# A change to a kernel

A Trainium2 kernel in Tile for eight cores. Each change is traced through the code before it is run; then its result is given, and at the end why.

## The inputs

From the reference program:

~~~python
kernel_name = 'mk_xattn_ffn_d1_seqx_r8_085450'
~~~

The reference program's inputs, by name, type and shape, before any split over the cores:

~~~text
x: bfloat16 [4, 256, 256]
ctx_1024: bfloat16 [4, 256, 128]
L0_xattn_in_proj_w: bfloat16 [256, 128]
L0_xattn_conv_w: bfloat16 [256, 1, 4]
L0_xattn_conv_b: bfloat16 [256]
L0_xattn_x_proj_w: bfloat16 [40, 256]
L0_xattn_dt_proj_w: bfloat16 [256, 8]
L0_xattn_dt_proj_b: bfloat16 [256]
L0_xattn_A_log: bfloat16 [256, 16]
L0_xattn_D: bfloat16 [256]
L0_ffn_router_w: bfloat16 [64, 256]
L0_ffn_w_gate: bfloat16 [64, 128, 256]
L0_ffn_w_up: bfloat16 [64, 128, 256]
L0_ffn_w_down: bfloat16 [64, 256, 128]
~~~

## The kernel

This version passes the check below.

~~~python
import ml_dtypes
import numpy as np
import concourse.bass as bass
from concourse import mybir
from concourse.libnrt import PhysicalAddress, get_dma_mask_from_physical, logical_to_physical_core_id
ACT = mybir.ActivationFunctionType
OP = mybir.AluOpType
BF = mybir.dt.bfloat16
F32 = mybir.dt.float32
ENG = mybir.EngineType
CAP = 32
def input_shard_spec():
    ab = ("core_a", "core_b")
    return {
        "x": (ab, "hbm", None),
        "ctx_1024": (ab, None, None),
        "L0_xattn_dt_proj_w": ("hbm", None),
        "L0_xattn_dt_proj_b": ("hbm",),
        "L0_xattn_A_log": ("hbm", None),
        "L0_xattn_D": ("hbm",),
        "L0_ffn_w_gate": (("core_a", "core_b", "hbm"), None, None),
        "L0_ffn_w_up": (("core_a", "core_b", "hbm"), None, None),
        "L0_ffn_w_down": (("core_a", "core_b", "hbm"), None, None),
    }
def route(arm, rank):
    dst = logical_to_physical_core_id(arm.logical - arm.logical % 8 + rank)
    return PhysicalAddress.from_phys(dst), get_dma_mask_from_physical(int(arm) % 128, dst)
def kernel(tc, ins, outs):
    nc = tc.nc
    V, S, G, T = nc.vector, nc.scalar, nc.gpsimd, nc.tensor
    out = outs[0]
    pid = nc.vector.partition_id()
    half = pid % 2
    other = 1 - half
    bf = lambda a: np.ascontiguousarray(a, dtype=np.float32).astype(ml_dtypes.bfloat16)
    eye = np.eye(128, dtype=np.float32)
    c_exp = nc.inline_tensor(bf(np.repeat(eye, 16, axis=1)), name="c_exp")
    pp = np.arange(128)
    cc_ = np.zeros((128, 264), np.float32)
    cc_[:, 0:128] = eye
    cc_[:, 128:256] = pp[:, None] < pp[None, :]
    cc_[:, 256:264] = (pp[:, None] // 16) == np.arange(8)[None, :]
    c_cst = nc.inline_tensor(bf(cc_), name="c_cst")
    c_iot = nc.inline_tensor(bf(np.tile(np.repeat(np.arange(CAP) + 1.0, 8)[None, :], (128, 1))), name="c_iot")
    with tc.manual_schedule(
        engines={ENG.Activation, ENG.DVE, ENG.PE, ENG.Pool}
    ), tc.sbuf_pool(name="cst", bufs=1) as P, tc.sbuf_pool(name="wrk", bufs=2) as W, tc.psum_pool(
        name="ps", bufs=2
    ) as PS:
        def sb(shape, dt, name):
            return P.tile(shape, dt, name=name)
        def bank(tag, dt=F32, bufs=None):
            return PS.tile([128, 512 if dt == F32 else 1024], dt, name=tag, tag=tag, bufs=bufs)
        cst = sb([128, 264], BF, "cst")
        iot_ = sb([128, 256], BF, "iot")
        ctx = sb([128, 2, 128], BF, "ctx")
        inw = sb([128, 2, 128], BF, "inw")
        xr = sb([128, 256], BF, "xr")
        cw = sb([128, 2, 4], BF, "cw")
        cbias = sb([128, 2], BF, "cbias")
        xp = sb([40, 256], BF, "xp")
        dtw = sb([128, 8], BF, "dtw")
        dtb = sb([128, 1], BF, "dtb")
        alog = sb([128, 16], BF, "alog")
        dsk = sb([128, 1], BF, "dsk")
        E = sb([128, 2048], BF, "E")
        rw = sb([64, 256], BF, "rw")
        wgn = sb([128, 8, 256], BF, "wgn")
        wun = sb([128, 8, 256], BF, "wun")
        wdn = sb([128, 2, 8, 128], BF, "wdn")
        idn = cst[:, 0:128]
        tri = cst[:, 128:256]
        s8 = cst[:, 256:264]
        iot = iot_[:].rearrange("p (s e) -> p s e", e=8)
        zero = sb([128, 512], BF, "zero")
        V.memset(zero[:], 0.0)
        dum = PS.tile([128, 512], F32, name="dum", tag="D", bufs=1)
        def warm(n, cols=512):
            for _ in range(n):
                T.matmul(dum[:, 0:cols], zero[:, 0:128], zero[:, 0:cols], start=True, stop=True)
        scr = sb([128, 16], BF, "scr")
        V.memset(scr[:, bass.ds(half, 1)], 0.0)
        V.memset(scr[:, bass.ds(other, 1)], 0.0)
        warm(7)
        ld = nc.sync.dma_start
        ldg = nc.gpsimd.dma_start
        ldg(out=cw[:], in_=ins["L0_xattn_conv_w"].rearrange("(c p) o k -> p c (o k)", p=128))
        ldg(out=alog[:], in_=ins["L0_xattn_A_log"][:, :])
        ldg(out=cbias[:], in_=ins["L0_xattn_conv_b"].rearrange("(c p) -> p c", p=128), allow_slow_non_contiguous=True)
        ldg(out=dtb[:], in_=ins["L0_xattn_dt_proj_b"].rearrange("(p o) -> p o", o=1))
        ldg(out=dsk[:], in_=ins["L0_xattn_D"].rearrange("(p o) -> p o", o=1))
        ld(out=xr[:], in_=ins["x"][0])
        ld(out=cst[:], in_=c_cst[:])
        ld(out=ctx[:], in_=ins["ctx_1024"][0].rearrange("(c p) d -> p c d", p=128))
        ld(out=inw[:], in_=ins["L0_xattn_in_proj_w"].rearrange("(c p) d -> p c d", p=128))
        ld(out=xp[:], in_=ins["L0_xattn_x_proj_w"][:, :])
        ld(out=dtw[:], in_=ins["L0_xattn_dt_proj_w"][:, :])
        ld(out=E[:], in_=c_exp[:])
        ld(out=rw[:], in_=ins["L0_ffn_router_w"][:, :])
        ld(out=iot_[:], in_=c_iot[:])
        ld(out=wgn[:], in_=ins["L0_ffn_w_gate"].rearrange("e i h -> i e h"))
        ld(out=wun[:], in_=ins["L0_ffn_w_up"].rearrange("e i h -> i e h"))
        for c in range(2):
            ld(out=wdn[:, c], in_=ins["L0_ffn_w_down"][:, c * 128 : c * 128 + 128, :].rearrange("e p i -> p e i"))
        yg = sb([128, 2, 128], BF, "yg")
        yr = sb([128, 128], BF, "yr")
        xnb = sb([128, 256], BF, "xnb")
        xna = sb([128, 8, 256], BF, "xna")
        pcs = [sb([128, 8, 8], BF, f"pcs{c}") for c in range(2)]
        pcr = [sb([128, 8, 8], BF, f"pcr{c}") for c in range(2)]
        part = [sb([128, 8, 128], BF, f"part{c}") for c in range(2)]
        rp = [sb([128, 8, 128], BF, f"rp{c}") for c in range(2)]
        fin = sb([128, 256], BF, "fin")
        fina = sb([128, 7, 256], BF, "fina")
        eps = sb([128, 1], F32, "eps")
        G.memset(eps[:], 1e-5)
        hT = sb([128, 259], BF, "hT")
        G.memset(hT[:, 0:3], 0.0)
        NDA = 5
        dA = [sb([128, 2, 256], F32, f"dA{k}") for k in range(NDA)]
        for k in range(NDA):
            G.memset(dA[k][:, :, 0:1], 0.0)
        G.memset(fina[:], 0.0)
        with tc.collective(
            replica_groups=[list(range(8))],
            shared_outs=[yr[:], xna[:], pcr[0][:], pcr[1][:], rp[0][:], rp[1][:], fina[:]],
            sems=7,
        ) as cc:
            s_y, s_x, s_p, s_c, s_r0, s_r1, s_f = cc.sems
            def send(dst, src_of, sem, rank_of):
                for arm in tc.SwitchCoreId([ENG.Pool], n=128):
                    r = arm.logical % 8
                    to = rank_of(r)
                    if to is not None:
                        pa, mask = route(arm, to)
                        cc.remote_dma(dst(r), src_of(r), remote_sem=sem, pid=pa.pnc, routing_id=pa.rid, dma_engine_mask=mask)
            S.preload_act_table_set("natural_log_exp_and_others")
            st = sb([128, 6], F32, "zst")
            mvz = sb([128, 2], F32, "zmv")
            rsz = sb([128, 1], F32, "rsz")
            V.bn_stats(out=st[:], in_=xr[:])
            V.bn_aggr(out=mvz[:], in_=st[:])
            S.activation(rsz[:], mvz[:, 1:2], ACT.Ln, bias=eps[:])
            S.activation(rsz[:], rsz[:], ACT.Exp, scale=-0.5)
            aexp = sb([128, 16], F32, "aexp")
            S.activation(aexp[:], alog[:], ACT.Exp)
            ph = bank("T", BF)
            for c in range(2):
                T.transpose(ph[:, c * 128 : c * 128 + 128], ctx[:, c], idn)
            S.activation(hT[:, 3:259], ph[:, 0:256], ACT.Copy)
            S.preload_act_table_set("silu_and_others")
            dg = [sb([128, 4, 128], BF, f"dg{c}") for c in range(2)]
            for c in range(2):
                for k in range(4):
                    V.tensor_scalar(out=dg[c][:, k], in0=idn, scalar1=cw[:, c, k : k + 1], scalar2=None, op0=OP.mult)
            nmz = sb([128, 1], F32, "nmz")
            V.scalar_tensor_tensor(out=nmz[:], in0=mvz[:, 0:1], scalar=-1.0, in1=rsz[:], op0=OP.mult, op1=OP.mult)
            wk = sb([128, 2, 4, 128], BF, "wk")
            px = [bank("B"), bank("B")]
            for c in range(2):
                pw = bank("A")
                T.matmul(pw[:], inw[:, c], dg[c][:].rearrange("p k e -> p (k e)"), start=True, stop=True)
                V.tensor_copy(out=wk[:, c].rearrange("p k e -> p (k e)"), in_=pw[:])
            pt = bank("T", BF)
            for c in range(2):
                T.transpose(pt[:, c * 40 : c * 40 + 40], xp[:, c * 128 : c * 128 + 128], idn[0:40, 0:40])
            T.transpose(pt[0:8, 128:256], dtw[:], idn)
            dwT = sb([8, 128], BF, "dwT")
            V.tensor_copy(out=dwT[:], in_=pt[0:8, 128:256])
            rst = sb([64, 6], F32, "rst")
            rmv = sb([64, 2], F32, "rmv")
            V.bn_stats(out=rst[:], in_=rw[:])
            V.bn_aggr(out=rmv[:], in_=rst[:])
            rwc = sb([64, 256], F32, "rwc")
            V.tensor_scalar(out=rwc[:], in0=rw[:], scalar1=rmv[:, 0:1], scalar2=None, op0=OP.subtract)
            for c in range(2):
                for k in range(4):
                    T.matmul(px[c][:, 0:256], wk[:, c, k], hT[:, k : k + 256], start=k == 0, stop=k == 3)
            pm = bank("A")
            for c in range(2):
                T.matmul(pm[:, c * 128 : c * 128 + 128], xp[0:8, c * 128 : c * 128 + 128], dwT[:], start=True, stop=True)
            mT = sb([128, 2, 128], BF, "mT")
            V.tensor_copy(out=mT[:].rearrange("p c d -> p (c d)"), in_=pm[:, 0:256])
            lB = sb([128, 2, 2, 8, 16], BF, "lB")
            for j in range(2):
                V.tensor_copy(
                    out=lB[:, j],
                    in_=pt[:, 0:80].rearrange("p (c m) -> p c m", c=2)[:, :, 8 + 16 * j : 24 + 16 * j].unsqueeze(2).to_broadcast([128, 2, 8, 16]),
                )
            aneg = sb([128, 16], BF, "aneg")
            G.tensor_scalar(out=aneg[:], in0=aexp[:], scalar1=-1.0, scalar2=None, op0=OP.mult)
            EA = sb([128, 2048], BF, "EA")
            for eng, lo, hi in ((V, 0, 72), (G, 72, 128)):
                eng.tensor_tensor(
                    out=EA[:, lo * 16 : hi * 16].rearrange("p (d n) -> p d n", n=16),
                    in0=E[:, lo * 16 : hi * 16].rearrange("p (d n) -> p d n", n=16),
                    in1=aneg[:].unsqueeze(1).to_broadcast([128, hi - lo, 16]),
                    op=OP.mult,
                )
            u = sb([128, 2, 256], BF, "u")
            sz = sb([128, 256], BF, "sz")
            S.activation(sz[:], xr[:], ACT.Silu, bias=nmz[:], scale=rsz[:])
            for c in range(2):
                S.activation(u[:, c], px[c][:, 0:256], ACT.Silu, bias=cbias[:, c : c + 1])
            S.preload_act_table_set("natural_log_exp_and_others")
            um = u[:, bass.ds(half, 1), :].rearrange("p a l -> p (a l)")
            uo = sb([128, 256], BF, "uo")
            V.tensor_copy(out=uo[:], in_=um)
            um = uo[:]
            pd = bank("A")
            for c in range(2):
                T.matmul(pd[:, 0:256], mT[:, c], u[:, c], start=c == 0, stop=c == 1)
            pbc = bank("B")
            for j in range(2):
                for c in range(2):
                    T.matmul(
                        pbc[:, j * 256 : j * 256 + 256], lB[:, j, c].rearrange("p r n -> p (r n)"), u[:, c],
                        start=c == 0, stop=c == 1,
                    )
            idf = sb([128, 128], F32, "idf")
            G.tensor_copy(out=idf[:], in_=idn)
            sa = sb([128, 256], F32, "sa")
            V.tensor_scalar(out=sa[:], in0=pd[:, 0:256], scalar1=dtb[:], scalar2=30.0, op0=OP.add, op1=OP.min)
            S.activation(sa[:], sa[:], ACT.Exp)
            S.activation(sa[:], sa[:], ACT.Ln, bias=1.0)
            BC = sb([128, 2, 256], BF, "BC")
            V.tensor_copy(out=BC[:].rearrange("p j l -> p (j l)"), in_=pbc[:])
            dt = sb([128, 256], BF, "dt")
            V.scalar_tensor_tensor(out=dt[:], in0=pd[:, 0:256], scalar=dtb[:], in1=sa[:], op0=OP.add, op1=OP.max)
            dtu = sb([128, 256], BF, "dtu")
            V.tensor_tensor(out=dtu[:], in0=dt[:], in1=um, op=OP.mult)
            du = sb([128, 256], BF, "du")
            psz = bank("T", BF)
            for h in range(2):
                T.transpose(psz[:, h * 128 : h * 128 + 128], sz[:, h * 128 : h * 128 + 128], idn)
            szT = sb([128, 256], BF, "szT")
            wgT = sb([128, 2, 8, 128], BF, "wgT")
            wuT = sb([128, 2, 8, 128], BF, "wuT")
            wdT = sb([128, 8, 256], BF, "wdT")
            def tr_gu(src, dst, kc, es, eng):
                p = bank("T", BF)
                n = len(es)
                for k, e in enumerate(es):
                    T.transpose(p[:, k * 128 : k * 128 + 128], src[:, e, kc * 128 : kc * 128 + 128], idn)
                evict(dst[:, kc, es[0] : es[0] + n].rearrange("p e i -> p (e i)"), p[:, 0 : n * 128], eng)
            def tr_d(q, eng):
                p = bank("T", BF)
                for k in range(4):
                    for hc in range(2):
                        T.transpose(p[:, k * 256 + hc * 128 : k * 256 + hc * 128 + 128], wdn[:, hc, 4 * q + k], idn)
                evict(wdT[:, 4 * q : 4 * q + 4].rearrange("p e h -> p (e h)"), p[:], eng)
            def evict(dst, src, eng):
                if eng == "S":
                    S.activation(dst, src, ACT.Copy)
                else:
                    V.tensor_copy(out=dst, in_=src)
            NCH = 8
            yps = PS.tile([128, 2, 128], F32, name="yps", tag="Y", bufs=1)
            state = {}
            def front(ch):
                pa = bank("A")
                pu = bank("B")
                for w, p, d in ((EA, pa, dt), (E, pu, dtu)) if ch == 0 else ((E, pu, dtu), (EA, pa, dt)):
                    for k in range(2):
                        g = 2 * ch + k
                        T.matmul(p[:, k * 256 : k * 256 + 256], w[:, g * 128 : g * 128 + 128], d[:], start=True, stop=True)
                da = dA[ch % NDA]
                db = W.tile([128, 2, 256], BF, name="db", bufs=5)
                bb = BC[:, 0:1, :].to_broadcast([128, 2, 256])
                if ch == 0:
                    V.tensor_tensor(out=db[:], in0=pu[:].rearrange("p (k l) -> p k l", k=2), in1=bb, op=OP.mult)
                else:
                    dU = W.tile([128, 2, 256], BF, name="dU", bufs=3)
                    S.activation(dU[:].rearrange("p k l -> p (k l)"), pu[:], ACT.Copy)
                    G.tensor_tensor(out=db[:], in0=dU[:], in1=bb, op=OP.mult)
                S.activation(da[:, :, 1:256], pa[:].rearrange("p (k l) -> p k l", k=2)[:, :, 1:256], ACT.Exp)
                state[ch] = [da, db]
            def scan(ch):
                da, db = state[ch]
                st = W.tile([128, 2, 256], BF, name="st", bufs=3)
                V.tensor_tensor_scan(
                    out=st[:].rearrange("p k l -> p (k l)"), data0=da[:].rearrange("p k l -> p (k l)"),
                    data1=db[:].rearrange("p k l -> p (k l)"), initial=0.0, op0=OP.mult, op1=OP.add,
                )
                state[ch] = st
            def back(ch, eng):
                m = W.tile([128, 2, 256], BF, name="m", bufs=3)
                eng.tensor_tensor(out=m[:], in0=state[ch][:], in1=BC[:, 1:2, :].to_broadcast([128, 2, 256]), op=OP.mult)
                for k in range(2):
                    g = 2 * ch + k
                    for h in range(2):
                        T.matmul(
                            yps[:, h, 8 * g : 8 * g + 8], m[:, k, h * 128 : h * 128 + 128], s8,
                            start=False, stop=ch == NCH - 1 and k == 1, skip_group_check=True,
                        )
            front(0)
            front(1)
            G.tensor_scalar(out=du[:], in0=uo[:], scalar1=dsk[:], scalar2=None, op0=OP.mult)
            front(2)
            scan(0)
            lo, hi = [0, 1, 2, 3], [4, 5, 6, 7]
            bg = {
                1: (wgn, wgT, 0, lo), 2: (wgn, wgT, 0, hi), 3: (wgn, wgT, 1, lo),
                4: (wgn, wgT, 1, hi), 5: (wun, wuT, 0, lo), 6: (wun, wuT, 0, hi),
            }
            for ch in range(1, NCH):
                if ch + 2 < NCH:
                    front(ch + 2)
                if ch in bg:
                    tr_gu(*bg[ch], "S")
                scan(ch)
                if ch == 1:
                    for h in range(2):
                        T.matmul(yps[:, h], du[:, h * 128 : h * 128 + 128], idn, start=h == 0, stop=False, skip_group_check=True)
                if ch == 4:
                    S.activation(szT[:], psz[:, 0:256], ACT.Copy)
                if ch >= 2:
                    back(ch - 2, G if ch - 2 in (2, 6) else V)
                warm(1)
            back(NCH - 2, V)
            back(NCH - 1, V)
            V.tensor_tensor(out=yg[:], in0=yps[:], in1=szT[:].rearrange("p (h d) -> p h d", h=2), op=OP.mult)
            send(lambda r: yr[:], lambda r: yg[:, 1 - r % 2], s_y, lambda r: r ^ 1)
            cc.wait_inc(s_y, 16, acquire=[yr[:]])
            x1 = sb([128, 256], F32, "x1")
            V.tensor_tensor(
                out=x1[:, bass.ds(half * 128, 128)], in0=xr[:, bass.ds(half * 128, 128)],
                in1=yg[:, bass.ds(half, 1), :].rearrange("p a d -> p (a d)"), op=OP.add,
            )
            tr_gu(wun, wuT, 1, list(range(8)), "S")
            prw = bank("A")
            for c in range(2):
                T.transpose(prw[:, c * 64 : c * 64 + 64], rwc[:, c * 128 : c * 128 + 128], idf[0:64, 0:64])
            rwT = sb([128, 2, 64], F32, "rwT")
            V.tensor_copy(out=rwT[:].rearrange("p c e -> p (c e)"), in_=prw[:, 0:128])
            tr_d(0, "S")
            V.tensor_tensor(
                out=x1[:, bass.ds(other * 128, 128)], in0=xr[:, bass.ds(other * 128, 128)], in1=yr[:], op=OP.add
            )
            pxn = bank("A")
            for c in range(2):
                T.transpose(pxn[:, c * 128 : c * 128 + 128], x1[:, c * 128 : c * 128 + 128], idf[:])
            st2 = sb([128, 6], F32, "st2")
            mv2 = sb([128, 2], F32, "mv2")
            rs2 = sb([128, 1], F32, "rs2")
            V.bn_stats(out=st2[:], in_=x1[:])
            V.bn_aggr(out=mv2[:], in_=st2[:])
            S.activation(rs2[:], mv2[:, 1:2], ACT.Ln, bias=eps[:])
            S.activation(rs2[:], rs2[:], ACT.Exp, scale=-0.5)
            x1T = sb([128, 2, 128], F32, "x1T")
            V.tensor_copy(out=x1T[:].rearrange("p c t -> p (c t)"), in_=pxn[:, 0:256])
            warm(1, 256)
            plg = bank("B")
            for c in range(2):
                T.matmul(plg[:, 0:64], x1T[:, c], rwT[:, c], start=c == 0, stop=c == 1)
            lg = plg[:, 0:64]
            warm(1)
            V.tensor_scalar(out=xnb[:], in0=x1[:], scalar1=mv2[:, 0:1], scalar2=rs2[:], op0=OP.subtract, op1=OP.mult)
            cc.remote_dma_broadcast_einops(xna[:], xnb[:], remote_sem=s_x, repeat="R t h -> S t R h")
            m8 = sb([128, 8], F32, "m8")
            V.max(out=m8[:], in_=lg)
            rep = sb([128, 64], F32, "rep")
            V.match_replace(out=rep[:], in_to_replace=m8[:], in_values=lg, imm_value=-3.0e38)
            sel = sb([128, 64], BF, "sel")
            V.tensor_tensor(out=sel[:], in0=rep[:], in1=lg, op=OP.not_equal)
            ppos = bank("A")
            T.matmul(ppos[:, 0:64], tri, sel[:], start=True, stop=True)
            nmx = sb([128, 1], F32, "nmx")
            V.scalar_tensor_tensor(out=nmx[:], in0=m8[:, 0:1], scalar=-1.0, in1=rs2[:], op0=OP.mult, op1=OP.mult)
            V.scalar_tensor_tensor(
                out=pcs[0][:], in0=ppos[:, 0:64].rearrange("p (s e) -> p s e", e=8), scalar=1.0,
                in1=sel[:].rearrange("p (s e) -> p s e", e=8), op0=OP.add, op1=OP.mult,
            )
            cc.remote_dma_broadcast_einops(pcr[0][:], pcs[0][:], remote_sem=s_p, rearrange="R t S e -> S t R e")
            ex = sb([128, 64], F32, "ex")
            sm = sb([128, 1], F32, "sm")
            S.activation(ex[:], lg, ACT.Exp, bias=nmx[:], scale=rs2[:], accum_out=sm[:])
            S.preload_act_table_set("silu_and_others")
            V.reciprocal(out=sm[:], in_=sm[:])
            V.scalar_tensor_tensor(
                out=pcs[1][:], in0=ex[:].rearrange("p (s e) -> p s e", e=8), scalar=sm[:],
                in1=sel[:].rearrange("p (s e) -> p s e", e=8), op0=OP.mult, op1=OP.mult,
            )
            cc.remote_dma_broadcast_einops(pcr[1][:], pcs[1][:], remote_sem=s_c, rearrange="R t S e -> S t R e")
            tr_d(1, "V")
            cc.wait_inc(s_p, 16, acquire=[pcr[0][:]])
            cc.wait_inc(s_x, 16, acquire=[xna[:]])
            cc.wait_inc(s_c, 16, acquire=[pcr[1][:]])
            warm(4)
            oh = sb([128, 8, CAP, 8], BF, "oh")
            ohw = sb([128, 8, CAP, 8], BF, "ohw")
            xg = sb([128, 2, 2, 8, 4, CAP], BF, "xg")
            hm = sb([128, 2, 8, 4, CAP], BF, "hm")
            pwT = sb([128, 2, 8, 128], BF, "pwT")
            def onehot(rh):
                rs = slice(4 * rh, 4 * rh + 4)
                V.tensor_tensor(
                    out=oh[:, rs], in0=iot.unsqueeze(1).to_broadcast([128, 4, CAP, 8]),
                    in1=pcr[0][:, rs].unsqueeze(2).to_broadcast([128, 4, CAP, 8]), op=OP.is_equal,
                )
            def onehot_w(rh):
                rs = slice(4 * rh, 4 * rh + 4)
                G.tensor_tensor(
                    out=ohw[:, rs], in0=oh[:, rs], in1=pcr[1][:, rs].unsqueeze(2).to_broadcast([128, 4, CAP, 8]), op=OP.mult
                )
            def gather(r, eng):
                pg = bank("A" if r % 2 else "B")
                for kc in range(2):
                    T.matmul(
                        pg[:, kc * 256 : kc * 256 + 256], xna[:, r, kc * 128 : kc * 128 + 128], oh[:, r].rearrange("p s e -> p (s e)"),
                        start=True, stop=True,
                    )
                src = pg[:].rearrange("p (k s e) -> p k e s", k=2, e=8)
                dst = xg[:, :, r // 4, :, r % 4, :]
                if eng == "S":
                    S.activation(dst, src, ACT.Copy)
                else:
                    V.tensor_copy(out=dst, in_=src)
            def experts(rh):
                for q in range(2):
                    pg = bank("A")
                    pu = bank("B")
                    for wt, p in ((wgT, pg), (wuT, pu)):
                        for j in range(4):
                            e = 4 * q + j
                            for kc in range(2):
                                T.matmul(
                                    p[:, j * 128 : j * 128 + 128], wt[:, kc, e], xg[:, kc, rh, e].rearrange("p r s -> p (r s)"),
                                    start=kc == 0, stop=kc == 1,
                                )
                    sg = W.tile([128, 512], BF, name="sg", bufs=2)
                    S.activation(sg[:], pg[:], ACT.Silu)
                    V.tensor_tensor(
                        out=hm[:, rh, 4 * q : 4 * q + 4].rearrange("p e r s -> p (e r s)"), in0=sg[:], in1=pu[:], op=OP.mult
                    )
            def scatter_w(rh):
                p = bank("T", BF)
                for q in range(2):
                    for k in range(4):
                        for j in range(4):
                            o = (q * 4 + k) * 128
                            T.transpose(p[32 * j : 32 * j + 32, o : o + 128], ohw[:, 4 * rh + k, :, 4 * q + j], idn, tile_position=(0, 32 * j))
                src = p[:].rearrange("p (q k t) -> p q k t", q=2, k=4)
                if rh:
                    V.tensor_copy(out=pwT[:, :, 4 * rh : 4 * rh + 4], in_=src)
                else:
                    S.activation(pwT[:, :, 4 * rh : 4 * rh + 4], src, ACT.Copy)
            def down(rh, k):
                py = bank("B" if k % 2 else "A")
                for q in range(2):
                    for j in range(4):
                        e = 4 * q + j
                        T.matmul(py[32 * j : 32 * j + 32, q * 256 : q * 256 + 256], hm[:, rh, e, k, :], wdT[:, e], start=True, stop=True, tile_position=(0, 32 * j))
                ys = W.tile([128, 512], BF, name="ys", bufs=8)
                if k % 2:
                    S.activation(ys[:], py[:], ACT.Copy)
                else:
                    V.tensor_copy(out=ys[:], in_=py[:])
                return ys
            def combine(c, rh, ys, eng):
                pc = bank("T")
                for k in range(4):
                    r = 4 * rh + k
                    for q in range(2):
                        T.matmul(
                            pc[:, k * 128 : k * 128 + 128], pwT[:, q, r], ys[r][:, q * 256 + c * 128 : q * 256 + c * 128 + 128],
                            start=q == 0, stop=q == 1,
                        )
                dst = part[c][:, 4 * rh : 4 * rh + 4].rearrange("p r h -> p (r h)")
                if eng == "S":
                    S.activation(dst, pc[:], ACT.Copy)
                else:
                    V.tensor_copy(out=dst, in_=pc[:])
            onehot(0)
            onehot_w(0)
            gather(0, "S")
            gather(1, "S")
            onehot(1)
            onehot_w(1)
            gather(2, "V")
            gather(3, "S")
            gather(4, "V")
            gather(5, "S")
            gather(6, "V")
            gather(7, "S")
            experts(0)
            scatter_w(0)
            experts(1)
            scatter_w(1)
            yss = [down(r // 4, r % 4) for r in range(8)]
            for c, s_r in ((0, s_r0), (1, s_r1)):
                combine(c, 0, yss, "S")
                combine(c, 1, yss, "V")
                cc.remote_dma_broadcast_einops(rp[c][:], part[c][:], remote_sem=s_r, rearrange="R t S h -> S t R h")
            cc.wait_inc(s_r0, 16, acquire=[rp[0][:]])
            cc.wait_inc(s_r1, 16, acquire=[rp[1][:]])
            warm(6)
            inc = {r: 0 for r in range(8)}
            for c in range(2):
                cs = slice(c * 128, c * 128 + 128)
                pf = bank("A" if c else "B")
                for r in range(8):
                    T.matmul(pf[:, 0:128], idn, rp[c][:, r], start=r == 0, stop=r == 7)
                V.tensor_tensor(out=fin[:, cs], in0=pf[:, 0:128], in1=x1[:, cs], op=OP.add)
                send(lambda r: fina[:, r - 1, cs], lambda r: fin[:, cs], s_f, lambda r: 0 if r else None)
            for arm in tc.SwitchCoreId([ENG.Pool], n=128):
                if arm.logical % 8 == 0:
                    me = int(arm) % 128
                    n = 0
                    for r in range(1, 8):
                        src = logical_to_physical_core_id(arm.logical + r)
                        n += 2 * get_dma_mask_from_physical(src, me).bit_count()
                    cc.wait_inc(s_f, n, acquire=[fina[:]])
        rows = out[:, :, :].rearrange("b (s p) f -> p (b s) f", s=2)
        nc.sync.dma_start(out=rows[:, 0, :], in_=fin[:])
        nc.sync.dma_start(out=rows[:, 1:8, :], in_=fina[:])
~~~

## The check

Each version is built for the chip and then run in the instruction-level simulator with its race detector on. The run must end, and the outputs must be finite and agree with the reference within bounds. A version can fail by a data race, a semaphore race, a deadlock, NaN or inf, wrong values, a read of memory that it has not written, or a refusal by the build. The simulator fills memory that was never written with NaN and refuses most reads of bytes that still belong to an earlier tile. Tile gives a tile its slot at its first write; tiles of one tag take their slots in the order in which the code first writes them, while other ready work may be reordered; a deadlock over slots is found when the kernel is built.

## Change 1, to the kernel above

~~~diff
--- before.py
+++ after.py
@@ -172,7 +172,11 @@
             V.bn_stats(out=rst[:], in_=rw[:])
             V.bn_aggr(out=rmv[:], in_=rst[:])
             rwc = sb([64, 256], F32, "rwc")
-            V.tensor_scalar(out=rwc[:], in0=rw[:], scalar1=rmv[:, 0:1], scalar2=None, op0=OP.subtract)
+            for c, h in enumerate((half, other)):
+                V.tensor_scalar(
+                    out=rwc[:, c * 128 : c * 128 + 128], in0=rw[:, bass.ds(h * 128, 128)], scalar1=rmv[:, 0:1], scalar2=None,
+                    op0=OP.subtract,
+                )
             for c in range(2):
                 for k in range(4):
                     T.matmul(px[c][:, 0:256], wk[:, c, k], hT[:, k : k + 256], start=k == 0, stop=k == 3)
@@ -243,12 +247,12 @@
                 for k, e in enumerate(es):
                     T.transpose(p[:, k * 128 : k * 128 + 128], src[:, e, kc * 128 : kc * 128 + 128], idn)
                 evict(dst[:, kc, es[0] : es[0] + n].rearrange("p e i -> p (e i)"), p[:, 0 : n * 128], eng)
-            def tr_d(q, eng):
+            def tr_d(q):
                 p = bank("T", BF)
                 for k in range(4):
                     for hc in range(2):
                         T.transpose(p[:, k * 256 + hc * 128 : k * 256 + hc * 128 + 128], wdn[:, hc, 4 * q + k], idn)
-                evict(wdT[:, 4 * q : 4 * q + 4].rearrange("p e h -> p (e h)"), p[:], eng)
+                return wdT[:, 4 * q : 4 * q + 4].rearrange("p e h -> p (e h)"), p[:]
             def evict(dst, src, eng):
                 if eng == "S":
                     S.activation(dst, src, ACT.Copy)
@@ -315,47 +319,48 @@
                 if ch == 4:
                     S.activation(szT[:], psz[:, 0:256], ACT.Copy)
                 if ch >= 2:
-                    back(ch - 2, G if ch - 2 in (2, 6) else V)
+                    back(ch - 2, G if ch - 2 == 5 else V)
                 warm(1)
             back(NCH - 2, V)
             back(NCH - 1, V)
             V.tensor_tensor(out=yg[:], in0=yps[:], in1=szT[:].rearrange("p (h d) -> p h d", h=2), op=OP.mult)
             send(lambda r: yr[:], lambda r: yg[:, 1 - r % 2], s_y, lambda r: r ^ 1)
             cc.wait_inc(s_y, 16, acquire=[yr[:]])
-            x1 = sb([128, 256], F32, "x1")
-            V.tensor_tensor(
-                out=x1[:, bass.ds(half * 128, 128)], in0=xr[:, bass.ds(half * 128, 128)],
-                in1=yg[:, bass.ds(half, 1), :].rearrange("p a d -> p (a d)"), op=OP.add,
-            )
+            xh = [sb([128, 128], F32, f"xh{c}") for c in range(2)]
+            pxn = [bank("A"), bank("B")]
+            st2 = sb([128, 2, 6], F32, "st2")
+            x1T = sb([128, 2, 128], F32, "x1T")
+            plg = PS.tile([128, 512], F32, name="plg", tag="Y", bufs=1)
+            def resid(c):
+                y = yr[:] if c else yg[:, bass.ds(half, 1), :].rearrange("p a d -> p (a d)")
+                V.tensor_tensor(out=xh[c][:], in0=xr[:, bass.ds((other if c else half) * 128, 128)], in1=y, op=OP.add)
+                T.transpose(pxn[c][:, 0:128], xh[c][:], idf[:])
+                V.bn_stats(out=st2[:, c], in_=xh[c][:])
+            resid(0)
             tr_gu(wun, wuT, 1, list(range(8)), "S")
             prw = bank("A")
             for c in range(2):
                 T.transpose(prw[:, c * 64 : c * 64 + 64], rwc[:, c * 128 : c * 128 + 128], idf[0:64, 0:64])
             rwT = sb([128, 2, 64], F32, "rwT")
+            V.tensor_copy(out=x1T[:, 0], in_=pxn[0][:, 0:128])
             V.tensor_copy(out=rwT[:].rearrange("p c e -> p (c e)"), in_=prw[:, 0:128])
-            tr_d(0, "S")
-            V.tensor_tensor(
-                out=x1[:, bass.ds(other * 128, 128)], in0=xr[:, bass.ds(other * 128, 128)], in1=yr[:], op=OP.add
-            )
-            pxn = bank("A")
-            for c in range(2):
-                T.transpose(pxn[:, c * 128 : c * 128 + 128], x1[:, c * 128 : c * 128 + 128], idf[:])
-            st2 = sb([128, 6], F32, "st2")
+            T.matmul(plg[:, 0:64], x1T[:, 0], rwT[:, 0], start=True, stop=False)
+            ptd = tr_d(0)
+            resid(1)
             mv2 = sb([128, 2], F32, "mv2")
             rs2 = sb([128, 1], F32, "rs2")
-            V.bn_stats(out=st2[:], in_=x1[:])
-            V.bn_aggr(out=mv2[:], in_=st2[:])
+            V.bn_aggr(out=mv2[:], in_=st2[:].rearrange("p c s -> p (c s)"))
             S.activation(rs2[:], mv2[:, 1:2], ACT.Ln, bias=eps[:])
             S.activation(rs2[:], rs2[:], ACT.Exp, scale=-0.5)
-            x1T = sb([128, 2, 128], F32, "x1T")
-            V.tensor_copy(out=x1T[:].rearrange("p c t -> p (c t)"), in_=pxn[:, 0:256])
-            warm(1, 256)
-            plg = bank("B")
-            for c in range(2):
-                T.matmul(plg[:, 0:64], x1T[:, c], rwT[:, c], start=c == 0, stop=c == 1)
+            V.tensor_copy(out=x1T[:, 1], in_=pxn[1][:, 0:128])
+            T.matmul(plg[:, 0:64], x1T[:, 1], rwT[:, 1], start=False, stop=True)
             lg = plg[:, 0:64]
-            warm(1)
-            V.tensor_scalar(out=xnb[:], in0=x1[:], scalar1=mv2[:, 0:1], scalar2=rs2[:], op0=OP.subtract, op1=OP.mult)
+            evict(*ptd, "S")
+            warm(2, 256)
+            for c, h in enumerate((half, other)):
+                V.tensor_scalar(
+                    out=xnb[:, bass.ds(h * 128, 128)], in0=xh[c][:], scalar1=mv2[:, 0:1], scalar2=rs2[:], op0=OP.subtract, op1=OP.mult
+                )
             cc.remote_dma_broadcast_einops(xna[:], xnb[:], remote_sem=s_x, repeat="R t h -> S t R h")
             m8 = sb([128, 8], F32, "m8")
             V.max(out=m8[:], in_=lg)
@@ -382,7 +387,10 @@
                 in1=sel[:].rearrange("p (s e) -> p s e", e=8), op0=OP.mult, op1=OP.mult,
             )
             cc.remote_dma_broadcast_einops(pcr[1][:], pcs[1][:], remote_sem=s_c, rearrange="R t S e -> S t R e")
-            tr_d(1, "V")
+            evict(*tr_d(1), "S")
+            x1 = sb([128, 256], F32, "x1")
+            for c, h in enumerate((half, other)):
+                V.tensor_copy(out=x1[:, bass.ds(h * 128, 128)], in_=xh[c][:])
             cc.wait_inc(s_p, 16, acquire=[pcr[0][:]])
             cc.wait_inc(s_x, 16, acquire=[xna[:]])
             cc.wait_inc(s_c, 16, acquire=[pcr[1][:]])
@@ -392,11 +400,11 @@
             xg = sb([128, 2, 2, 8, 4, CAP], BF, "xg")
             hm = sb([128, 2, 8, 4, CAP], BF, "hm")
             pwT = sb([128, 2, 8, 128], BF, "pwT")
-            def onehot(rh):
-                rs = slice(4 * rh, 4 * rh + 4)
+            def onehot(r0, n):
+                rs = slice(r0, r0 + n)
                 V.tensor_tensor(
-                    out=oh[:, rs], in0=iot.unsqueeze(1).to_broadcast([128, 4, CAP, 8]),
-                    in1=pcr[0][:, rs].unsqueeze(2).to_broadcast([128, 4, CAP, 8]), op=OP.is_equal,
+                    out=oh[:, rs], in0=iot.unsqueeze(1).to_broadcast([128, n, CAP, 8]),
+                    in1=pcr[0][:, rs].unsqueeze(2).to_broadcast([128, n, CAP, 8]), op=OP.is_equal,
                 )
             def onehot_w(rh):
                 rs = slice(4 * rh, 4 * rh + 4)
@@ -404,7 +412,7 @@
                     out=ohw[:, rs], in0=oh[:, rs], in1=pcr[1][:, rs].unsqueeze(2).to_broadcast([128, 4, CAP, 8]), op=OP.mult
                 )
             def gather(r, eng):
-                pg = bank("A" if r % 2 else "B")
+                pg = bank("BABATTYD"[r], bufs=1 if r > 5 else None)
                 for kc in range(2):
                     T.matmul(
                         pg[:, kc * 256 : kc * 256 + 256], xna[:, r, kc * 128 : kc * 128 + 128], oh[:, r].rearrange("p s e -> p (s e)"),
@@ -471,18 +479,15 @@
                     S.activation(dst, pc[:], ACT.Copy)
                 else:
                     V.tensor_copy(out=dst, in_=pc[:])
-            onehot(0)
+            onehot(0, 2)
+            onehot(2, 2)
             onehot_w(0)
             gather(0, "S")
             gather(1, "S")
-            onehot(1)
+            onehot(4, 4)
             onehot_w(1)
-            gather(2, "V")
-            gather(3, "S")
-            gather(4, "V")
-            gather(5, "S")
-            gather(6, "V")
-            gather(7, "S")
+            for r in range(2, 8):
+                gather(r, "VS"[r % 2])
             experts(0)
             scatter_w(0)
             experts(1)
@@ -494,22 +499,21 @@
                 cc.remote_dma_broadcast_einops(rp[c][:], part[c][:], remote_sem=s_r, rearrange="R t S h -> S t R h")
             cc.wait_inc(s_r0, 16, acquire=[rp[0][:]])
             cc.wait_inc(s_r1, 16, acquire=[rp[1][:]])
-            warm(6)
-            inc = {r: 0 for r in range(8)}
+            warm(4)
             for c in range(2):
                 cs = slice(c * 128, c * 128 + 128)
                 pf = bank("A" if c else "B")
                 for r in range(8):
                     T.matmul(pf[:, 0:128], idn, rp[c][:, r], start=r == 0, stop=r == 7)
                 V.tensor_tensor(out=fin[:, cs], in0=pf[:, 0:128], in1=x1[:, cs], op=OP.add)
-                send(lambda r: fina[:, r - 1, cs], lambda r: fin[:, cs], s_f, lambda r: 0 if r else None)
+            send(lambda r: fina[:, r - 1], lambda r: fin[:], s_f, lambda r: 0 if r else None)
             for arm in tc.SwitchCoreId([ENG.Pool], n=128):
                 if arm.logical % 8 == 0:
                     me = int(arm) % 128
                     n = 0
                     for r in range(1, 8):
                         src = logical_to_physical_core_id(arm.logical + r)
-                        n += 2 * get_dma_mask_from_physical(src, me).bit_count()
+                        n += get_dma_mask_from_physical(src, me).bit_count()
                     cc.wait_inc(s_f, n, acquire=[fina[:]])
         rows = out[:, :, :].rearrange("b (s p) f -> p (b s) f", s=2)
         nc.sync.dma_start(out=rows[:, 0, :], in_=fin[:])
~~~

### Trace

1. The diff, hunk by hunk.
 - `rwc` is written in two column blocks, block 0 from `half`, block 1 from `other`.
 - `tr_d` returns its destination and its T bank; the caller evicts later.
 - `back` runs on G for chunk 5 instead of chunk 2.
 - `x1` becomes `xh[0]`, `xh[1]`; `pxn` becomes an A and a B bank; `st2` is [128, 2, 6]; `plg` moves to tag Y, `bufs=1`.
 - `xnb` is written in two halves; `x1` is rebuilt after `tr_d(1)`.
 - `onehot` takes a start and a count; `gather` takes its tag from `"BABATTYD"`, with `bufs=1` for r = 6 and 7.
 - The late `warm(6)` becomes `warm(4)`; `inc` goes; one final `send` replaces two, and `n` loses its factor 2.

2. Does the column permutation agree on both sides of the router product? On an odd core half = 1, other = 0. `rwc[:, 0:128]` takes rw columns 128..255, and `xh[0]` takes xr columns 128..255 plus `yg[:, 1]`. `x1T[:, 0]` meets `rwT[:, 0]`, both from block 0. Block 1 is columns 0..127 on both sides, with `yr`. A sum over 256 features does not depend on block order. The offsets are used on V, where `half` comes from `nc.vector.partition_id()`. The logits agree.

3. Is the split statistic sound? `V.bn_stats(out=st2[:, c], in_=xh[c][:])` writes 6 values for each 128-column half; `bn_aggr` receives 12 values, two equal groups. Both are written before the aggregate in V's code order, and Tile supplies the waits. The resulting mean and variance cover 256 columns, in either order.

4. Who writes `x1` before the final add? Two `V.tensor_copy` lines with `bass.ds(h * 128, 128)`, h = half then other, cover all 256 columns; `fin` reads it far later. `xnb` is covered likewise before its broadcast. Nothing is left unwritten.

5. Chunk 5 on G: `back(5, G)` is reached at ch = 7, since ch - 2 runs 0..5. Its operands `state[5]`, BC and m are SBUF bf16, so GpSimd touches no PSUM. The m slots go 5, 6, 7 over three buffers, and st7's slot was st4's, read by back(4) at ch = 6. It closes.

6. Tag Y: `yps` is read last by the `yg` product on V. `plg` gets its slot at `T.matmul(plg[:, 0:64], x1T[:, 0], ...)`, which depends through `xh[0]` on that same `yg`. The release precedes the write. `plg` is opened with `start=True` and closed with `start=False, stop=True`; no other matmul writes this bank between them, so the `first_mm` clearing that the Trainium skill's PSUM page describes cannot strike it. Its last reader is the `ex` activation, long before gather(6).

7. Tags A, B, T up to the gathers. `pxn[0]` and `prw` take two A slots, evicted by V to `x1T[:, 0]` and `rwT`. `pxn[1]` takes B at resid(1). `tr_d(0)` holds one T bank until `evict(*ptd, "S")`; PE needs no further T slot before that, except `tr_d(1)` afterwards. No cycle arises here. A matmul reads `x1T[:, 0]` after V copies it, and that copy awaits only the first transpose.

8. PSUM space: A 2, B 2, T 2, Y 1, D 1, in all 8 banks. `gather` allocates a [128, 512] F32 bank, 2048 bytes, under each tag; the shared T slots are of that size too. No extra bank is demanded. SBUF grows by about 1 KiB a partition for `xh`, so no sum is needed.

9. The gather tags by trip: r = 0 B, 1 A, 2 B, 3 A, 4 T, 5 T, 6 Y, 7 D. For r = 4 and 5, both earlier T tiles (`tr_d(0)` and `tr_d(1)`) are evicted on S before the gather evictions. r = 6 follows step 6. For r = 7 the tag is D with one buffer, and its earlier tile is `dum = PS.tile([128, 512], F32, name="dum", tag="D", bufs=1)`.

10. When is `dum` released? Its accessors are the matmuls of `warm`: `T.matmul(dum[:, 0:cols], zero[:, 0:128], ...)`. They run at the start, in the scan loop, after `plg`, as `warm(4)` ahead of the gathers, and again as `warm(4)` after the waits on `s_r0` and `s_r1`. One tile object serves all of them; `warm` makes no new tile. A slot is freed after every accessor of its tile, so `dum` holds D through the last `warm(4)`.

11. Can gather(7) start without that? Its first matmul writes a new tile of tag D and needs the only slot. That needs the four late matmuls, later in PE code order. The block opens `tc.manual_schedule` with `ENG.PE` in its engines, so PE's order follows the code. Gather(7) then waits for instructions behind it on its own queue. Further, `experts(0)` needs `xg[:, :, 1]`-type data only partly, but `experts(1)` reads r = 7, and the result feeds `rp`, hence the waits ahead of the late `warm(4)`.

12. Could the late `warm(4)` be moved forward instead? Its operands are `zero` and `dum`, so no data ties it to the waits; reordering of ready work would free the slot. The use of PE under the manual schedule speaks against it, and this is the one uncertainty.

13. Remaining places. The one-hots: `onehot(0, 2)` and `onehot(2, 2)` cover rows 0..3 before `onehot_w(0)`; `onehot(4, 4)` covers the rest. The final send: each of cores 1..7 now sends once, [128, 256], to `fina[:, r - 1]`, and `n` adds one mask count for each sender, so increments and wait agree. `fin` is complete, both halves, before that send. These close.

14. Weighing: the arithmetic, semaphores and new operands hold. The single-slot tag D is asked for by gather(7) while `dum` still has four later writes on the same engine. In code order that is a cycle on every run, found when the kernel is built. The forecast is a deadlock over the slot, with some room left for reordering of the late warm-up matmuls.

Verdict before the run: it deadlocks (chance of passing: 35 in 100).

### Result

The version deadlocked.

~~~text
concourse.bass_interp.DeadlockException: Deadlock detected!
Tile D_751 (needed by I-752, InstMatmult from kernel.py::417) is waiting for a slot of tag 'D' (without tag= or offset=, a tile's tag is its name) of pool 'ps' (bufs=1); all of that tag's slots are held by dum_126.
If the tiles on a line above must be live at the same time, raise bufs= for their tag or give some of them another tag.
Core 0, ins I-753, InstMatmult from kernel.py::417 deadlocked waiting for instruction I-752, InstMatmult from kernel.py::417 to start in instruction I-753
Core 0, ins I-754, InstActivation from kernel.py::424 deadlocked waiting for instruction I-753, InstMatmult from kernel.py::417 to complete in instruction I-754
Core 0, ins I-754, InstActivation from kernel.py::424 deadlocked waiting for instruction I-752, InstMatmult from kernel.py::417 to complete in instruction I-754
Core 0, ins I-757, InstMatmult from kernel.py::435 deadlocked waiting for instruction I-753, InstMatmult from kernel.py::417 to start in instruction I-757
Core 0, ins I-758, InstMatmult from kernel.py::435 deadlocked waiting for instruction I-757, InstMatmult from kernel.py::435 to start in instruction I-758
Core 0, ins I-759, InstMatmult from kernel.py::435 deadlocked waiting for instruction I-758, InstMatmult from kernel.py::435 to start in instruction I-759
Core 0, ins I-761, InstMatmult from kernel.py::435 deadlocked waiting for instruction I-760, InstMatmult from concourse/kernel
~~~

## Trying a fix

Steps 10 and 11 found it. `D_751` is the tile of `gather(7)`, needed by I-752 at line 417; `dum_126` holds the only slot of tag `D`, because the late `warm(4)` still writes it. Those late matmuls need a tile of their own after `gather(7)`.

~~~diff
--- before.py
+++ after.py
@@ -500,4 +500,5 @@
             cc.wait_inc(s_r0, 16, acquire=[rp[0][:]])
             cc.wait_inc(s_r1, 16, acquire=[rp[1][:]])
+            dum = PS.tile([128, 512], F32, name="dum", tag="D", bufs=1)
             warm(4)
             for c in range(2):
~~~

`warm` looks `dum` up at each call, so the rebinding gives the last four matmuls a new tile. The first `dum` then ends with the `warm(4)` ahead of the gathers, which precedes `gather(7)` on PE. The new tile waits only for the S eviction of `gather(7)`. Tag `D` stays at one bank. A fault behind the deadlock, in the split router product, tag Y or the single final send, remains the risk, but the recount finds none. Chance of passing: 88 in 100.

The patched version passed the check.

The run confirms that a second `dum` tile before the late `warm(4)` closes the build deadlock; the patched version was not run on a chip. The patch cures the fault and gives up nothing of the change: `gather(7)` keeps tag `D`, and the late matmuls already followed it on PE. Tag `B` for `gather(7)`, with its two slots and without the `bufs=1`, looks like another place, but no run tried it. No run tested any hunk of change 1 alone.

## Why change 1 failed

The deciding rule is that a slot comes free only after the last access to its tile, and the PE queue follows code order under the manual schedule. The message names `dum_126` as the holder of the slot and shows I-753 held until I-752 starts; the patch ends the first `dum` earlier, and it passed. Before change 1, `dum` was the only tile of its tag, so its long life across all `warm` calls held nobody up.

On a chip. The build stops while the instructions are being ordered, so no program exists and nothing reaches a chip.

The trace in hindsight. The forecast was right, and steps 10 and 11 decided it: one `dum` for every `warm`, one D slot, PE in code order.

Step 11 is false on "`experts(0)` needs `xg[:, :, 1]`-type data only partly": `experts(0)` reads `xg[:, kc, 0, e]` and nothing of index 1. It is also false on the chain "hence the waits ahead of the late `warm(4)`": `cc.wait_inc` here executes nothing and does not hold `warm`, which uses `zero` and `dum`. PE order alone keeps the late call behind `gather(7)`.

Step 12's doubt, a guess about moving the late matmuls, is settled: the message shows PE instructions held in order. The pass of the patched version bears out the judgement of step 14 that the rest of the change holds in the check.

To carry over. When a change puts a tile on a tag whose slots may all be held, find each holder's last access in code order: under a manual schedule, if the engine that makes the new tile's first write is in its engines and accesses every holder again after it, no slot comes free for that tile.
